# A change to a kernel

A Trainium2 kernel in Tile for eight cores. Each change is traced through the code before it is run; then its result is given, and at the end why.

## The inputs

From the reference program:

~~~python
kernel_name = 'mk_decoder_preln_d1_seqx_r4_aaf2dd'
~~~

The reference program's inputs, by name, type and shape, before any split over the cores:

~~~text
x: bfloat16 [4, 512, 512]
ctx_2048: bfloat16 [4, 512, 512]
L0_attn_W_qkv: bfloat16 [512, 1536]
L0_attn_W_out: bfloat16 [512, 512]
L0_attn_b_out: bfloat16 [512]
L0_xattn_Wq: bfloat16 [512, 512]
L0_xattn_Wk: bfloat16 [512, 512]
L0_xattn_Wv: bfloat16 [512, 512]
L0_ffn_router_weight: bfloat16 [512, 64]
L0_ffn_gate_proj: bfloat16 [64, 512, 192]
L0_ffn_up_proj: bfloat16 [64, 512, 192]
L0_ffn_down_proj: bfloat16 [64, 192, 512]
~~~

## The kernel

This version passes the check below.

~~~python
import numpy as np
import ml_dtypes
import concourse.bass as bass
import concourse.tile as tile
from concourse import mybir
F32 = mybir.dt.float32
F16 = mybir.dt.float16
BF = mybir.dt.bfloat16
I32 = mybir.dt.int32
ALU = mybir.AluOpType
AF = mybir.ActivationFunctionType
AX = mybir.AxisListType
ALLC = ("core_a", "core_b", "hbm")
NEG = -60000.0
def input_shard_spec():
    return {
        "x": (("core_a", "core_b"), None, None),
        "ctx_2048": (("core_a", "core_b"), None, None),
        "L0_ffn_gate_proj": (ALLC, None, None),
        "L0_ffn_up_proj": (ALLC, None, None),
        "L0_ffn_down_proj": (ALLC, None, None),
    }
def _consts():
    p = np.arange(128)
    inv = 1.0 / 10000.0 ** (np.arange(0, 32, 2, dtype=np.float64) / 32)
    ang = np.repeat(np.arange(512)[None, :] * inv[:, None], 2, axis=0)
    cos = np.tile(np.cos(ang), (4, 1))
    sin = np.tile(np.sin(ang), (4, 1))
    own = p[:, None] >= p[None, :]
    prev = p[None, :] >= p[:, None]
    full = np.where(np.concatenate([prev, own], 1), 0.0, NEG)
    first = np.where(np.concatenate([np.zeros_like(prev), own], 1), 0.0, NEG)
    half = np.zeros((2, 128, 1024), np.float16)
    for h in range(2):
        pos = np.concatenate([np.arange(128, 256), np.arange(h * 256, h * 256 + 256)])
        half[h, :, 0:384] = cos[:, pos]
        half[h, :, 384:768] = sin[:, pos]
        half[h, :, 768:1024] = full if h else first
    rot = np.zeros((128, 128))
    ev = np.arange(0, 128, 2)
    rot[ev + 1, ev] = -1.0
    rot[ev, ev + 1] = 1.0
    strict = (p[:, None] < p[None, :]) * 1.0
    iota = np.tile(np.arange(16.0)[None], (128, 1))
    c16 = np.concatenate([np.eye(128), rot, full, strict, np.ones((128, 128)), iota, (p[None, :] % 16 == p[:, None]) * 1.0], 1).astype(np.float16)
    msk = (np.arange(8)[None, :] == (p[:, None] // 16)) * 1.0
    par = np.stack([((p // 16) % 2 == k) * 1.0 for k in range(2)], 1)
    tokv = (np.arange(16)[None, :] * 128 + p[:, None]) - 2047.0
    dummy = 2048.0 + np.arange(2)[None, :] * 128 + p[:, None]
    eps = np.tile(np.array([[1e-5, 1e-6]]), (128, 1))
    c32 = np.concatenate([msk, par, tokv, dummy, eps], 1).astype(np.float32)
    return half, c16, c32, np.eye(128).astype(ml_dtypes.bfloat16)
def kernel(tc: tile.TileContext, ins: dict, outs: list) -> None:
    nc = tc.nc
    groups = [list(range(8))]
    half_np, c16_np, c32_np, ib_np = _consts()
    half_d = nc.inline_tensor(half_np, name="k_half")
    c16_d = nc.inline_tensor(c16_np, name="k_c16")
    c32_d = nc.inline_tensor(c32_np, name="k_c32")
    ib_d = nc.inline_tensor(ib_np, name="k_ib")
    XA = nc.dram_tensor("xa_all", [2048, 512], F16)
    OB = nc.dram_tensor("ob_all", [2048, 512], BF)
    PC = nc.dram_tensor("pc_part", [2304, 512], BF)
    x_d, ctx_d = ins["x"], ins["ctx_2048"]
    pid = nc.sync.partition_id()
    half = nc.sync.snap(pid % 2)
    with (
        tc.sbuf_pool(name="const", bufs=1) as C,
        tc.sbuf_pool(name="work", bufs=2) as W,
        tc.sbuf_pool(name="exps", bufs=4) as X,
        tc.sbuf_pool(name="gath", bufs=2) as GP,
        tc.psum_pool(name="psc", bufs=2) as PS,
        tc.psum_pool(name="pmm", bufs=2) as PM,
        tc.psum_pool(name="pav", bufs=2) as PA,
    ):
        nc.scalar.preload_act_table_set("natural_log_exp_and_others")
        xs = C.tile([128, 3, 512], BF, name="xs")
        nc.sync.dma_start(out=xs[:, 1:3, :], in_=x_d[0, bass.ds(half * 256, 256), :].rearrange("(t p) d -> p t d", p=128))
        nc.sync.dma_start(out=xs[:, 0, :], in_=x_d[0, 128:256, :])
        c32 = C.tile([128, c32_np.shape[1]], F32, name="c32")
        nc.scalar.dma_start(out=c32[:], in_=c32_d[:, :])
        c16 = C.tile([128, c16_np.shape[1]], F16, name="c16")
        nc.scalar.dma_start(out=c16[:], in_=c16_d[:, :])
        ib = C.tile([128, 128], BF, name="ib")
        nc.scalar.dma_start(out=ib[:], in_=ib_d[:, :])
        wqkv = C.tile([128, 4, 1536], BF, name="slot_wqkv")
        wq_src = ins["L0_attn_W_qkv"][:, :].rearrange("(k p) f -> p k f", p=128)
        hc_t = C.tile([128, 1024], F16, name="hc_t")
        raw = C.tile([128, 4, 4, 512], BF, name="slot_raw")
        ctx = raw[:, 3]
        wraw = {"Wk": raw[:, 0], "Wv": raw[:, 1], "Wq": raw[:, 2]}
        def load_raw(nm):
            nc.scalar.dma_start(out=wraw[nm], in_=ins["L0_xattn_" + nm][:, :].rearrange("(t p) d -> p t d", p=128))
        nc.sync.dma_start(out=wqkv[:, :, 0:384], in_=wq_src[:, :, 0:384])
        nc.sync.dma_start(out=hc_t[:], in_=half_d[bass.ds(half, 1), :, :].rearrange("o p f -> (o p) f"))
        nc.scalar.dma_start(out=ctx, in_=ctx_d[0, :, :].rearrange("(t p) d -> p t d", p=128))
        nc.sync.dma_start(out=wqkv[:, :, 384:768], in_=wq_src[:, :, 384:768])
        load_raw("Wk")
        nc.sync.dma_start(out=wqkv[:, :, 768:1152], in_=wq_src[:, :, 768:1152])
        nc.sync.dma_start(out=wqkv[:, :, 1152:1536], in_=wq_src[:, :, 1152:1536])
        load_raw("Wv")
        load_raw("Wq")
        bout = C.tile([128, 512], BF, name="bout")
        nc.scalar.dma_start(out=bout[:], in_=ins["L0_attn_b_out"][:].partition_broadcast(128))
        wout = C.tile([128, 4, 512], BF, name="wout")
        nc.sync.dma_start(out=wout[:], in_=ins["L0_attn_W_out"][:, :].rearrange("(t p) d -> p t d", p=128))
        wr = C.tile([128, 4, 64], BF, name="wr")
        nc.sync.dma_start(out=wr[:], in_=ins["L0_ffn_router_weight"][:, :].rearrange("(t p) d -> p t d", p=128))
        wg = C.tile([128, 8, 4, 192], BF, name="wg")
        for e in range(8):
            nc.sync.dma_start(out=wg[:, e], in_=ins["L0_ffn_gate_proj"][e].rearrange("(p k) i -> p k i", k=4))
        zt = C.tile([128, 512], BF, name="zt")
        nc.gpsimd.memset(zt[:], 0.0)
        nc.gpsimd.tensor_tensor(zt[:, 0:8], zt[:, 0:8], zt[:, 8:16], ALU.add)
        nc.sync.dma_start(out=PC[:, :].rearrange("(a p) d -> p a d", p=128), in_=zt[:].unsqueeze(1).to_broadcast([128, 18, 512]))
        idf = c16[:, 0:128]
        rotm = c16[:, 128:256]
        mask1 = c16[:, 256:512]
        strict = c16[:, 512:640]
        ones = c16[:, 640:768]
        iota = c16[:, 768:784]
        rep16 = c16[0:16, 784:912]
        msk8 = c32[:, 0:8]
        parm = c32[:, 8:10]
        tokv = c32[:, 10:26]
        dummy = c32[:, 26:28]
        eps5 = c32[:, 28:29]
        eps6 = c32[:, 29:30]
        cosT = hc_t[:, 0:384]
        sinT = hc_t[:, 384:768]
        mask0 = hc_t[:, 768:1024]
        def rsqrt(dst, src, scale, eps):
            nc.scalar.activation(dst, src, AF.Ln, bias=eps, scale=scale)
            nc.scalar.activation(dst, dst, AF.Exp, scale=-0.5)
        def layernorm(dst, src):
            st = W.tile([128, 6], F32, name="ln_st")
            mv = W.tile([128, 2], F32, name="ln_mv")
            rs = W.tile([128, 1], F32, name="ln_rs")
            nc.vector.bn_stats(st[:], src)
            nc.vector.bn_aggr(mv[:], st[:])
            rsqrt(rs[:], mv[:, 1:2], 1.0, eps5)
            nc.vector.tensor_scalar(dst, src, mv[:, 0:1], rs[:], ALU.subtract, ALU.mult)
        xnT = C.tile([128, 4, 384], F16, name="xnT")
        for t in (1, 2, 0):
            xn = W.tile([128, 512], F16, name="xn")
            layernorm(xn[:], xs[:, t, :])
            pt = PM.tile([128, 4, 128], F16, name="mm")
            for k in range(4):
                nc.tensor.transpose(pt[:, k, :], xn[:, k * 128:(k + 1) * 128], idf)
            nc.vector.tensor_copy(xnT[:, :, t * 128:(t + 1) * 128], pt[:])
        xres = C.tile([128, 2, 512], F32, name="xres")
        for t in range(2):
            nc.gpsimd.tensor_tensor(xres[:, t, :], xs[:, 1 + t, :], bout[:], ALU.add)
        wv3 = wqkv[:].rearrange("p k (f c) -> p k f c", c=3)
        qT = C.tile([128, 4, 256], F16, name="qT")
        kT = C.tile([128, 4, 384], F16, name="kT")
        def qkv_units():
            for hc in range(4):
                for c, n0, dst in ((0, 128, qT), (1, 0, kT)):
                    n = 384 - n0
                    pq = PM.tile([128, n], F32, name="mm")
                    for k in range(4):
                        nc.tensor.matmul(pq[:], lhsT=wv3[:, k, hc * 128:(hc + 1) * 128, c], rhs=xnT[:, k, n0:384], start=(k == 0), stop=(k == 3))
                    qs = W.tile([128, n], F16, name="rp_s%d" % c)
                    nc.scalar.copy(qs[:], pq[:])
                    pr = PA.tile([128, n], F32, name="av")
                    nc.tensor.matmul(pr[:], lhsT=rotm, rhs=qs[:], start=True, stop=True)
                    t1 = W.tile([128, n], F16, name="rp_1%d" % c)
                    t2 = W.tile([128, n], F16, name="rp_2%d" % c)
                    nc.gpsimd.tensor_tensor(t1[:], qs[:], cosT[:, n0:384], ALU.mult)
                    nc.vector.tensor_tensor(t2[:], pr[:], sinT[:, n0:384], ALU.mult)
                    nc.vector.tensor_tensor(dst[:, hc, :], t1[:], t2[:], ALU.add)
                    yield
            for t in range(3):
                pv = PM.tile([128, 512], F32, name="mm")
                for k in range(4):
                    nc.tensor.matmul(pv[:], lhsT=xnT[:, k, t * 128:(t + 1) * 128], rhs=wv3[:, k, :, 2], start=(k == 0), stop=(k == 3))
                nc.scalar.copy(vS[:, t, :, 0:32], pv[:].rearrange("p (h d) -> p h d", d=32))
                yield
        vS = C.tile([128, 3, 16, 33], F16, name="vS")
        nc.gpsimd.memset(vS[:, :, :, 32:33], 1.0)
        def load_wu():
            wu = C.tile([128, 8, 4, 192], BF, name="slot_wqkv")
            for e in range(8):
                nc.sync.dma_start(out=wu[:, e], in_=ins["L0_ffn_up_proj"][e].rearrange("(p k) i -> p k i", k=4))
            return wu
        wT = C.tile([128, 4, 4, 512], BF, name="slot_wT")
        def transposed(src, idx):
            dst = wT[:, idx]
            for i2 in range(2):
                pt = PS.tile([128, 2, 4, 128], BF, name="sc")
                for ii in range(2):
                    for o in range(4):
                        i = i2 * 2 + ii
                        nc.tensor.transpose(pt[:, ii, o, :], src[:, o, i * 128:(i + 1) * 128], ib[:])
                (nc.scalar.copy if i2 else nc.vector.tensor_copy)(dst[:, i2 * 2:i2 * 2 + 2, :], pt[:].rearrange("p a o f -> p a (o f)"))
                yield
        def self_attention(qb, x1):
            mask = mask1 if qb else mask0
            o = W.tile([128, 512], F16, name="sa_o")
            for hp in range(2):
                av = PA.tile([128, 8, 33], F32, name="av")
                for gp in range(2):
                    sc = PS.tile([128, 2, 2, 256], F32, name="sc")
                    for gi in range(2):
                        nc.tensor.matmul(sc[:, gi], lhsT=idf, rhs=mask.unsqueeze(1).to_broadcast([128, 2, 256]), start=True, stop=False)
                    for gi in range(2):
                        g = gp * 2 + gi
                        for hi in range(2):
                            hc = hp * 2 + hi
                            nc.tensor.matmul(sc[:, gi, hi, :], lhsT=qT[32 * g:32 * g + 32, hc, qb * 128:qb * 128 + 128], rhs=kT[32 * g:32 * g + 32, hc, qb * 128:qb * 128 + 256], start=False, stop=(hi == 1))
                    nm = W.tile([128, 4], F32, name="sa_nm")
                    scv = sc[:].rearrange("p g h k -> p (g h) k")
                    nc.vector.tensor_reduce(nm[:], scv, axis=AX.X, op=ALU.max)
                    scale = 1.0 / np.sqrt(32.0)
                    nc.vector.tensor_scalar(nm[:], nm[:], -scale, None, ALU.mult)
                    pe = W.tile([128, 4, 256], F16, name="sa_p")
                    for j in range(4):
                        nc.scalar.activation(pe[:, j, :], scv[:, j, :], AF.Exp, bias=nm[:, j:j + 1], scale=scale)
                    pt = PM.tile([128, 8, 128], F16, name="mm")
                    for j in range(8):
                        nc.tensor.transpose(pt[:, j, :], pe[:, j // 2, (j % 2) * 128:(j % 2) * 128 + 128], idf)
                    pT = W.tile([128, 8, 128], F16, name="sa_pT")
                    nc.vector.tensor_copy(pT[:], pt[:])
                    for gi in range(2):
                        for hi in range(2):
                            hh = hi * 4 + gp * 2 + gi
                            head = hp * 8 + hh
                            for b in range(2):
                                nc.tensor.matmul(av[:, hh, :], lhsT=pT[:, (gi * 2 + hi) * 2 + b, :], rhs=vS[:, qb + b, head, :], start=(b == 0), stop=(b == 1))
                    yield
                rc = W.tile([128, 8, 1], F32, name="sa_rc")
                nc.vector.reciprocal(rc[:], av[:, :, 32:33])
                nc.vector.tensor_tensor(o[:, hp * 256:hp * 256 + 256].rearrange("p (h d) -> p h d", d=32), av[:, :, 0:32], rc[:].to_broadcast([128, 8, 32]), ALU.mult)
            pt = PM.tile([128, 4, 128], F16, name="mm")
            for k in range(4):
                nc.tensor.transpose(pt[:, k, :], o[:, k * 128:(k + 1) * 128], idf)
            oT = W.tile([128, 4, 128], F16, name="sa_oT")
            nc.vector.tensor_copy(oT[:], pt[:])
            pp = PM.tile([128, 512], F32, name="mm")
            for k in range(4):
                nc.tensor.matmul(pp[:], lhsT=oT[:, k, :], rhs=wout[:, k, :], start=(k == 0), stop=(k == 3))
            nc.vector.tensor_tensor(x1, pp[:], xres[:, qb, :], ALU.add)
            yield
        def xq(qb, x1, qx):
            xn = W.tile([128, 512], F16, name="xn")
            layernorm(xn[:], x1)
            pt = PM.tile([128, 4, 128], F16, name="mm")
            for k in range(4):
                nc.tensor.transpose(pt[:, k, :], xn[:, k * 128:(k + 1) * 128], idf)
            xT = W.tile([128, 4, 128], F16, name="x2T")
            nc.vector.tensor_copy(xT[:], pt[:])
            yield
            pq = PM.tile([128, 512], F32, name="mm")
            for k in range(4):
                nc.tensor.matmul(pq[:], lhsT=xT[:, k, :], rhs=wqT[:, k, :], start=(k == 0), stop=(k == 3))
            yield
            sq = W.tile([128, 512], F32, name="xq_sq")
            nc.scalar.activation(sq[:], pq[:], AF.Square)
            ss = W.tile([128, 32], F32, name="xq_ss")
            nc.vector.tensor_reduce(ss[:], sq[:].rearrange("p (h d) -> p h d", d=16), axis=AX.X, op=ALU.add)
            rsqrt(ss[:], ss[:], 1.0 / 16, eps6)
            qh = W.tile([128, 512], F16, name="xq_h")
            nc.vector.tensor_tensor(qh[:].rearrange("p (h d) -> p h d", d=16), pq[:].rearrange("p (h d) -> p h d", d=16), ss[:].unsqueeze(2).to_broadcast([128, 32, 16]), ALU.mult)
            pt = PM.tile([128, 4, 128], F16, name="mm")
            for k in range(4):
                nc.tensor.transpose(pt[:, k, :], qh[:, k * 128:(k + 1) * 128], idf)
            for par in range(2):
                nc.vector.tensor_scalar(qx[:, :, par, :], pt[:], parm[:, par:par + 1], None, ALU.mult)
            yield
        kx = C.tile([128, 4, 512], F16, name="kx")
        vx = C.tile([128, 4, 32, 17], F16, name="vx")
        nc.gpsimd.memset(vx[:, :, :, 16:17], 1.0)
        ctxT = wT[:, 0]
        wkvT = [wT[:, 1], wT[:, 2]]
        wqT = wT[:, 3]
        def ctx_units():
            yield from transposed(ctx, 0)
            yield from transposed(wraw["Wk"], 1)
            yield from transposed(wraw["Wv"], 2)
            for t in range(4):
                yield from ctx_tile(t)
            yield from transposed(wraw["Wq"], 3)
        def ctx_tile(t):
            kh = W.tile([128, 512], F16, name="kh")
            for r in range(2):
                pk = PS.tile([128, 512], F32, name="sc")
                for k in range(4):
                    nc.tensor.matmul(pk[:], lhsT=ctxT[:, k, t * 128:(t + 1) * 128], rhs=wkvT[r][:, k, :], start=(k == 0), stop=(k == 3))
                pkv = pk[:].rearrange("p (h d c) -> p h d c", d=16, c=2)
                sq = W.tile([128, 16, 16], F32, name="kx_sq")
                nc.scalar.activation(sq[:], pkv[:, :, :, 0], AF.Square)
                ss = W.tile([128, 16], F32, name="kx_ss")
                nc.vector.tensor_reduce(ss[:], sq[:], axis=AX.X, op=ALU.add)
                rsqrt(ss[:], ss[:], 1.0 / 16, eps6)
                nc.vector.tensor_tensor(kh[:, r * 256:r * 256 + 256].rearrange("p (h d) -> p h d", d=16), pkv[:, :, :, 0], ss[:].unsqueeze(2).to_broadcast([128, 16, 16]), ALU.mult)
                nc.scalar.copy(vx[:, t, r * 16:r * 16 + 16, 0:16], pkv[:, :, :, 1])
                yield
            pt = PS.tile([128, 4, 128], F16, name="sc")
            for k in range(4):
                nc.tensor.transpose(pt[:, k, :], kh[:, k * 128:(k + 1) * 128], idf)
            nc.vector.tensor_copy(kx[:, :, t * 128:(t + 1) * 128], pt[:])
            yield
        def xattention(qb, qx, x1, x2):
            for f in range(4):
                av = PA.tile([128, 8, 17], F32, name="av")
                for gp in range(2):
                    ex = []
                    for cp in range(2):
                        sc = PS.tile([128, 2, 2, 256], F32, name="sc")
                        for gi in range(2):
                            g = gp * 2 + gi
                            for ci in range(2):
                                c = cp * 2 + ci
                                nc.tensor.matmul(sc[:, gi, ci, :], lhsT=kx[32 * g:32 * g + 32, f, c * 128:c * 128 + 128], rhs=qx[32 * g:32 * g + 32, f, :, :], start=True, stop=True)
                        e = X.tile([128, 2, 2, 2, 128], F16, name="ex")
                        nc.scalar.activation(e[:].rearrange("p a b c q -> p (a b c q)"), sc[:].rearrange("p a b q -> p (a b q)"), AF.Exp, scale=0.25)
                        ex.append(e)
                        yield
                    for gi in range(2):
                        for par in range(2):
                            hh = (gp * 2 + gi) * 2 + par
                            for c in range(4):
                                nc.tensor.matmul(av[:, hh, :], lhsT=ex[c // 2][:, gi, c % 2, par, :], rhs=vx[:, c, f * 8 + hh, :], start=(c == 0), stop=(c == 3))
                rc = W.tile([128, 8, 1], F32, name="xa_rc")
                nc.vector.reciprocal(rc[:], av[:, :, 16:17])
                t = W.tile([128, 8, 16], F32, name="xa_t")
                nc.vector.tensor_tensor(t[:], av[:, :, 0:16], rc[:].to_broadcast([128, 8, 16]), ALU.mult)
                nc.gpsimd.tensor_tensor(x2[:, f * 128:(f + 1) * 128], x1[:, f * 128:(f + 1) * 128], t[:].rearrange("p h d -> p (h d)"), ALU.add)
                yield
        def route(qb, xn3):
            pt = PM.tile([128, 4, 128], F16, name="mm")
            for k in range(4):
                nc.tensor.transpose(pt[:, k, :], xn3[:, k * 128:(k + 1) * 128], idf)
            xT = W.tile([128, 4, 128], F16, name="x2T")
            nc.vector.tensor_copy(xT[:], pt[:])
            pl = PM.tile([128, 64], F32, name="mm")
            for k in range(4):
                nc.tensor.matmul(pl[:], lhsT=xT[:, k, :], rhs=wr[:, k, :], start=(k == 0), stop=(k == 3))
            lg = W.tile([128, 64], F32, name="r_lg")
            nc.vector.tensor_copy(lg[:], pl[:])
            m8 = W.tile([128, 8], F32, name="r_m8")
            nc.vector.max(m8[:], lg[:])
            n0 = W.tile([128, 1], F32, name="r_n0")
            nc.vector.tensor_scalar(n0[:], m8[:, 0:1], -1.0, None, ALU.mult)
            e8 = W.tile([128, 8], F32, name="r_e8")
            s8 = W.tile([128, 1], F32, name="r_s8")
            nc.scalar.activation(e8[:], m8[:], AF.Exp, bias=n0[:], accum_out=s8[:])
            ea = W.tile([128, 64], F32, name="r_ea")
            nc.scalar.activation(ea[:], lg[:], AF.Exp, bias=n0[:])
            lr = W.tile([128, 64], F32, name="r_lr")
            nc.vector.match_replace(lr[:], m8[:], lg[:], -3.0e38)
            sel = W.tile([128, 64], F32, name="r_sel")
            nc.vector.tensor_tensor(sel[:], lr[:], lg[:], ALU.not_equal)
            rs = W.tile([128, 1], F32, name="r_rs")
            nc.vector.reciprocal(rs[:], s8[:])
            nc.vector.tensor_scalar(ea[:], ea[:], rs[:], 1e-30, ALU.mult, ALU.max)
            gt = C.tile([128, 64], F32, name="r_g%d" % qb)
            nc.vector.tensor_tensor(gt[:], ea[:], sel[:], ALU.mult)
            return gt
        GA = C.tile([128, 8, 2, 8], F32, name="GA")
        AA = C.tile([128, 8, 2, 512], BF, name="AA")
        XAv = XA[:, :].rearrange("(r b p) d -> r b p d", r=8, b=2)
        with tc.collective(replica_groups=groups, shared_outs=[GA[:], AA[:], OB[:], XA[:, :]], sems=6) as cc:
            s_x0, s_x1, s_g0, s_g1, s_a, s_o = cc.sems
            x1s = [xres[:, b, :] for b in range(2)]
            x2s = x1s
            incs = [None, None]
            qxs = [C.tile([128, 4, 2, 128], F16, name="qx%d" % b) for b in range(2)]
            def head(qb):
                yield from self_attention(qb, x1s[qb])
                yield from xq(qb, x1s[qb], qxs[qb])
            def tail(qb):
                xn3 = C.tile([128, 512], F16, name="xn3_%d" % qb)
                layernorm(xn3[:], x2s[qb])
                ix = cc.remote_dma_broadcast_einops(XAv[:, qb], xn3[:], remote_sem=(s_x0, s_x1)[qb], repeat="R p f -> S R p f")
                yield
                gt = route(qb, xn3)
                ig = cc.remote_dma_broadcast_einops(GA[:, :, qb, :], gt[:].rearrange("p (s e) -> p s e", s=8), remote_sem=(s_g0, s_g1)[qb], rearrange="R p S e -> S p R e")
                incs[qb] = (ix, ig)
                yield
            def run(*streams):
                live = list(streams)
                while live:
                    for st, n in list(live):
                        for _ in range(n):
                            if next(st, StopIteration) is StopIteration:
                                live.remove((st, n))
                                break
            run((qkv_units(), 1), (ctx_units(), 1))
            wu = load_wu()
            h1 = head(1)
            def first(it, n):
                for _ in range(n):
                    next(it)
                    yield
            run((head(0), 1))
            run((xattention(0, qxs[0], x1s[0], x2s[0]), 2), (h1, 1))
            run((xattention(1, qxs[1], x1s[1], x2s[1]), 2), (tail(0), 1))
            run((tail(1), 1))
            for qb in range(2):
                cc.wait_inc((s_g0, s_g1)[qb], incs[qb][1], acquire=[GA[:]])
                cc.wait_inc((s_x0, s_x1)[qb], incs[qb][0], acquire=[XA[:, :]])
            wd = C.tile([96, 8, 2, 512], BF, name="slot_wT")
            for e in range(8):
                nc.sync.dma_start(out=wd[:, e], in_=ins["L0_ffn_down_proj"][e].rearrange("(c p) d -> p c d", p=96))
            gav = GA[:].rearrange("p r b e -> p (r b) e")
            sel = C.tile([128, 16, 8], F16, name="sel")
            nc.vector.tensor_scalar(sel[:], gav, 0.0, None, ALU.is_gt)
            wgt = C.tile([128, 16, 8], F16, name="wgt")
            nc.gpsimd.tensor_copy(wgt[:], gav)
            tkv = C.tile([128, 16, 8], F16, name="tkv")
            nc.gpsimd.tensor_tensor(tkv[:], sel[:], tokv.unsqueeze(2).to_broadcast([128, 16, 8]), ALU.mult)
            pp = PM.tile([128, 16, 8], F32, name="mm")
            nc.tensor.matmul(pp[:], lhsT=strict, rhs=sel[:], start=True, stop=False)
            for j in range(15):
                n = 15 - j
                nc.tensor.matmul(pp[:, j + 1:16, :], lhsT=ones, rhs=sel[:, j:j + 1, :].to_broadcast([128, n, 8]), start=False, stop=(j == 14))
            pi = C.tile([128, 128], I32, name="pi")
            nc.vector.tensor_copy(pi[:], pp[:].rearrange("p j e -> p (j e)"))
            hii = C.tile([128, 128], I32, name="hii")
            nc.vector.tensor_scalar(hii[:], pi[:], 4, None, ALU.logical_shift_right)
            loi = C.tile([128, 128], I32, name="loi")
            nc.vector.tensor_scalar(loi[:], pi[:], 15, None, ALU.bitwise_and)
            hif = C.tile([128, 128], F16, name="hif")
            nc.vector.tensor_copy(hif[:], hii[:])
            lof = C.tile([128, 128], F16, name="lof")
            nc.vector.tensor_copy(lof[:], loi[:])
            iob = iota.unsqueeze(1).to_broadcast([128, 128, 16])
            oh = C.tile([128, 4, 128, 16], F16, name="slot_raw")
            ohl = oh[:, 0]
            nc.vector.tensor_tensor(ohl, lof[:].unsqueeze(2).to_broadcast([128, 128, 16]), iob, ALU.is_equal)
            ohh = oh[:, 1]
            nc.vector.tensor_tensor(ohh, hif[:].unsqueeze(2).to_broadcast([128, 128, 16]), iob, ALU.is_equal)
            rr = oh[:, 2:4]
            nc.vector.tensor_tensor(rr[:, 0], ohh, tkv[:].rearrange("p j e -> p (j e)").unsqueeze(2).to_broadcast([128, 128, 16]), ALU.mult)
            nc.vector.tensor_tensor(rr[:, 1], ohh, wgt[:].rearrange("p j e -> p (j e)").unsqueeze(2).to_broadcast([128, 128, 16]), ALU.mult)
            pt16 = PM.tile([16, 8, 2, 16], F32, name="mm")
            for e in range(8):
                for j in range(16):
                    nc.tensor.matmul(pt16[:, e], lhsT=ohl[:, j * 8 + e, :], rhs=rr[:, :, j * 8 + e, :], start=(j == 0), stop=(j == 15))
            t16 = C.tile([16, 256], F16, name="t16")
            nc.vector.tensor_copy(t16[:], pt16[:].rearrange("p e t h -> p (e t h)"))
            pw = PM.tile([128, 8, 2, 16], F32, name="mm")
            nc.tensor.matmul(pw[:].rearrange("p e t h -> p (e t h)"), lhsT=rep16, rhs=t16[:], start=True, stop=True)
            tw = C.tile([128, 32, 8], F32, name="tw")
            nc.vector.tensor_tensor(tw[:], pw[:].rearrange("p e t (h a) -> p (e t h) a", a=8), msk8.unsqueeze(1).to_broadcast([128, 32, 8]), ALU.mult)
            slots = C.tile([128, 8, 2, 2], F32, name="slots")
            nc.vector.tensor_reduce(slots[:].rearrange("p e t h -> p (e t h)"), tw[:], axis=AX.X, op=ALU.add)
            gidx = C.tile([128, 8, 2], I32, name="gidx")
            tokf = C.tile([128, 8, 2], F32, name="tokf")
            nc.vector.tensor_scalar(tokf[:], slots[:, :, 0, :], 2047.0, None, ALU.add)
            nc.vector.tensor_copy(gidx[:], tokf[:])
            val = C.tile([128, 8, 2], F32, name="val")
            nc.vector.tensor_scalar(val[:], slots[:, :, 1, :], 0.0, None, ALU.is_gt)
            dm = dummy.unsqueeze(1).to_broadcast([128, 8, 2])
            nc.vector.tensor_tensor(tokf[:], tokf[:], dm, ALU.subtract)
            nc.vector.tensor_tensor(tokf[:], tokf[:], val[:], ALU.mult)
            sidx = C.tile([128, 8, 2], I32, name="sidx")
            nc.vector.tensor_tensor(sidx[:], tokf[:], dm, ALU.add)
            def gather(e):
                xe = GP.tile([128, 2, 512], F16, name="xe")
                for h in range(2):
                    nc.gpsimd.indirect_dma_start(out=xe[:, h, :], out_offset=None, in_=XA[:, :], in_offset=bass.IndirectOffsetOnAxis(ap=gidx[:, e, h:h + 1], axis=0))
                return xe
            prev = []
            for e in range(8):
                xe = gather(e)
                pt = PM.tile([128, 4, 2, 128], F16, name="mm")
                for h in range(2):
                    xv = xe[:, h, :].rearrange("p (d k) -> p k d", k=4)
                    for k in range(4):
                        nc.tensor.transpose(pt[:, k, h, :], xv[:, k, :], idf)
                xeT = GP.tile([128, 4, 256], F16, name="xeT")
                nc.vector.tensor_copy(xeT[:], pt[:].rearrange("p k h s -> p k (h s)"))
                gu = PS.tile([128, 2, 2, 256], F32, name="sc")
                for w, ws in ((0, wg), (1, wu)):
                    for c in range(2):
                        for k in range(4):
                            nc.tensor.matmul(gu[0:96, w, c, :], lhsT=ws[:, e, k, c * 96:(c + 1) * 96], rhs=xeT[:, k, :], start=(k == 0), stop=(k == 3))
                sg = GP.tile([96, 2, 256], F32, name="sg")
                nc.scalar.activation(sg[:], gu[0:96, 0], AF.Silu)
                hT = GP.tile([96, 2, 256], BF, name="hT")
                nc.vector.tensor_tensor(hT[:], sg[:], gu[0:96, 1], ALU.mult)
                cur = []
                for h in range(2):
                    py = PA.tile([128, 512], F32, name="av")
                    for c in range(2):
                        nc.tensor.matmul(py[:], lhsT=hT[:, c, h * 128:(h + 1) * 128], rhs=wd[:, e, c, :], start=(c == 0), stop=(c == 1))
                    yt = GP.tile([128, 512], BF, name="yt%d" % h)
                    if h == 0:
                        nc.scalar.mul(yt[:], py[:], slots[:, e, 1, h:h + 1])
                    else:
                        nc.vector.tensor_scalar(yt[:], py[:], slots[:, e, 1, h:h + 1], None, ALU.mult)
                    i = nc.gpsimd.indirect_dma_start(out=PC[:, :], out_offset=bass.IndirectOffsetOnAxis(ap=sidx[:, e, h:h + 1], axis=0), in_=yt[:], in_offset=None, compute_op=ALU.add)
                    if cur:
                        tc.declare_no_dep(i.ins, cur[0].ins, reason="slots of one expert are distinct tokens")
                    cur.append(i)
            ia = cc.remote_dma_broadcast_einops(AA[:], PC[0:2048, :].rearrange("(s b p) d -> s p b d", s=8, b=2), remote_sem=s_a, rearrange="R S p b d -> S p R b d")
            cc.wait_inc(s_a, ia, acquire=[AA[:]])
            fin = C.tile([128, 2, 512], BF, name="fin")
            for b in range(2):
                pf = PM.tile([128, 512], F32, name="mm")
                for r in range(8):
                    nc.tensor.matmul(pf[:], lhsT=ib[:], rhs=AA[:, r, b, :], start=(r == 0), stop=(r == 7))
                nc.vector.tensor_tensor(fin[:, b, :], pf[:], x2s[b], ALU.add)
            io = cc.remote_dma_broadcast_einops(OB[:, :].rearrange("(r b p) d -> r p b d", r=8, b=2), fin[:], remote_sem=s_o, repeat="R p b d -> S R p b d")
            cc.wait_inc(s_o, io, acquire=[OB[:, :]])
        outv = outs[0][:, :, :].rearrange("n s d -> (n s) d")
        for q in range(4):
            nc.sync.dma_start(out=outv[q * 512:(q + 1) * 512], in_=OB[q * 512:(q + 1) * 512])
~~~

## The check

Each version is built for the chip and then run in the instruction-level simulator with its race detector on. The run must end, and the outputs must be finite and agree with the reference within bounds. A version can fail by a data race, a semaphore race, a deadlock, NaN or inf, wrong values, a read of memory that it has not written, or a refusal by the build. The simulator fills memory that was never written with NaN and refuses most reads of bytes that still belong to an earlier tile. Tile gives a tile its slot at its first write; tiles of one tag take their slots in the order in which the code first writes them, while other ready work may be reordered; a deadlock over slots is found when the kernel is built.

## Change 1, to the kernel above

~~~diff
--- before.py
+++ after.py
@@ -47,8 +47,7 @@
     par = np.stack([((p // 16) % 2 == k) * 1.0 for k in range(2)], 1)
     tokv = (np.arange(16)[None, :] * 128 + p[:, None]) - 2047.0
     dummy = 2048.0 + np.arange(2)[None, :] * 128 + p[:, None]
-    eps = np.tile(np.array([[1e-5, 1e-6]]), (128, 1))
-    c32 = np.concatenate([msk, par, tokv, dummy, eps], 1).astype(np.float32)
+    c32 = np.concatenate([msk, par, tokv, dummy], 1).astype(np.float32)
     return half, c16, c32, np.eye(128).astype(ml_dtypes.bfloat16)
 def kernel(tc: tile.TileContext, ins: dict, outs: list) -> None:
     nc = tc.nc
@@ -124,8 +123,11 @@
         parm = c32[:, 8:10]
         tokv = c32[:, 10:26]
         dummy = c32[:, 26:28]
-        eps5 = c32[:, 28:29]
-        eps6 = c32[:, 29:30]
+        epst = C.tile([128, 2], F32, name="epst")
+        nc.vector.memset(epst[:, 0:1], 1e-5)
+        nc.vector.memset(epst[:, 1:2], 1e-6)
+        eps5 = epst[:, 0:1]
+        eps6 = epst[:, 1:2]
         cosT = hc_t[:, 0:384]
         sinT = hc_t[:, 384:768]
         mask0 = hc_t[:, 768:1024]
@@ -198,36 +200,30 @@
         def self_attention(qb, x1):
             mask = mask1 if qb else mask0
             o = W.tile([128, 512], F16, name="sa_o")
+            scale = 1.0 / np.sqrt(32.0)
             for hp in range(2):
                 av = PA.tile([128, 8, 33], F32, name="av")
-                for gp in range(2):
-                    sc = PS.tile([128, 2, 2, 256], F32, name="sc")
-                    for gi in range(2):
-                        nc.tensor.matmul(sc[:, gi], lhsT=idf, rhs=mask.unsqueeze(1).to_broadcast([128, 2, 256]), start=True, stop=False)
-                    for gi in range(2):
-                        g = gp * 2 + gi
-                        for hi in range(2):
-                            hc = hp * 2 + hi
-                            nc.tensor.matmul(sc[:, gi, hi, :], lhsT=qT[32 * g:32 * g + 32, hc, qb * 128:qb * 128 + 128], rhs=kT[32 * g:32 * g + 32, hc, qb * 128:qb * 128 + 256], start=False, stop=(hi == 1))
-                    nm = W.tile([128, 4], F32, name="sa_nm")
-                    scv = sc[:].rearrange("p g h k -> p (g h) k")
-                    nc.vector.tensor_reduce(nm[:], scv, axis=AX.X, op=ALU.max)
-                    scale = 1.0 / np.sqrt(32.0)
-                    nc.vector.tensor_scalar(nm[:], nm[:], -scale, None, ALU.mult)
-                    pe = W.tile([128, 4, 256], F16, name="sa_p")
+                for g in range(4):
+                    sc = PM.tile([128, 2, 256], F32, name="mm")
+                    ms = W.tile([128, 2, 256], F32, name="sa_ms")
+                    nm = W.tile([128, 2], F32, name="sa_nm")
+                    pe = W.tile([128, 2, 256], F16, name="sa_p")
+                    for hi in range(2):
+                        hc = hp * 2 + hi
+                        nc.tensor.matmul(sc[:, hi, :], lhsT=qT[32 * g:32 * g + 32, hc, qb * 128:qb * 128 + 128], rhs=kT[32 * g:32 * g + 32, hc, qb * 128:qb * 128 + 256], start=True, stop=True)
+                    for hi in range(2):
+                        nc.vector.tensor_tensor_reduce(out=ms[:, hi, :], in0=sc[:, hi, :], in1=mask, scale=-scale, scalar=3.0e38, op0=ALU.add, op1=ALU.min, accum_out=nm[:, hi:hi + 1])
+                        nc.scalar.activation(pe[:, hi, :], ms[:, hi, :], AF.Exp, bias=nm[:, hi:hi + 1], scale=-1.0)
+                    yield
+                    pt = PM.tile([128, 4, 128], F16, name="mm")
                     for j in range(4):
-                        nc.scalar.activation(pe[:, j, :], scv[:, j, :], AF.Exp, bias=nm[:, j:j + 1], scale=scale)
-                    pt = PM.tile([128, 8, 128], F16, name="mm")
-                    for j in range(8):
                         nc.tensor.transpose(pt[:, j, :], pe[:, j // 2, (j % 2) * 128:(j % 2) * 128 + 128], idf)
-                    pT = W.tile([128, 8, 128], F16, name="sa_pT")
+                    pT = W.tile([128, 4, 128], F16, name="sa_pT")
                     nc.vector.tensor_copy(pT[:], pt[:])
-                    for gi in range(2):
-                        for hi in range(2):
-                            hh = hi * 4 + gp * 2 + gi
-                            head = hp * 8 + hh
-                            for b in range(2):
-                                nc.tensor.matmul(av[:, hh, :], lhsT=pT[:, (gi * 2 + hi) * 2 + b, :], rhs=vS[:, qb + b, head, :], start=(b == 0), stop=(b == 1))
+                    for hi in range(2):
+                        hh = hi * 4 + g
+                        for b in range(2):
+                            nc.tensor.matmul(av[:, hh, :], lhsT=pT[:, hi * 2 + b, :], rhs=vS[:, qb + b, hp * 8 + hh, :], start=(b == 0), stop=(b == 1))
                     yield
                 rc = W.tile([128, 8, 1], F32, name="sa_rc")
                 nc.vector.reciprocal(rc[:], av[:, :, 32:33])
@@ -278,24 +274,24 @@
             yield from transposed(ctx, 0)
             yield from transposed(wraw["Wk"], 1)
             yield from transposed(wraw["Wv"], 2)
+            yield from transposed(wraw["Wq"], 3)
             for t in range(4):
                 yield from ctx_tile(t)
-            yield from transposed(wraw["Wq"], 3)
         def ctx_tile(t):
             kh = W.tile([128, 512], F16, name="kh")
+            pk = PS.tile([128, 2, 512], F32, name="sc")
             for r in range(2):
-                pk = PS.tile([128, 512], F32, name="sc")
                 for k in range(4):
-                    nc.tensor.matmul(pk[:], lhsT=ctxT[:, k, t * 128:(t + 1) * 128], rhs=wkvT[r][:, k, :], start=(k == 0), stop=(k == 3))
-                pkv = pk[:].rearrange("p (h d c) -> p h d c", d=16, c=2)
-                sq = W.tile([128, 16, 16], F32, name="kx_sq")
-                nc.scalar.activation(sq[:], pkv[:, :, :, 0], AF.Square)
-                ss = W.tile([128, 16], F32, name="kx_ss")
-                nc.vector.tensor_reduce(ss[:], sq[:], axis=AX.X, op=ALU.add)
-                rsqrt(ss[:], ss[:], 1.0 / 16, eps6)
-                nc.vector.tensor_tensor(kh[:, r * 256:r * 256 + 256].rearrange("p (h d) -> p h d", d=16), pkv[:, :, :, 0], ss[:].unsqueeze(2).to_broadcast([128, 16, 16]), ALU.mult)
-                nc.scalar.copy(vx[:, t, r * 16:r * 16 + 16, 0:16], pkv[:, :, :, 1])
-                yield
+                    nc.tensor.matmul(pk[:, r], lhsT=ctxT[:, k, t * 128:(t + 1) * 128], rhs=wkvT[r][:, k, :], start=(k == 0), stop=(k == 3))
+            pkv = pk[:].rearrange("p r (h d c) -> p (r h) d c", d=16, c=2)
+            sq = W.tile([128, 32, 16], F32, name="kx_sq")
+            nc.scalar.activation(sq[:], pkv[:, :, :, 0], AF.Square)
+            ss = W.tile([128, 32], F32, name="kx_ss")
+            nc.vector.tensor_reduce(ss[:], sq[:], axis=AX.X, op=ALU.add)
+            rsqrt(ss[:], ss[:], 1.0 / 16, eps6)
+            nc.vector.tensor_tensor(kh[:].rearrange("p (h d) -> p h d", d=16), pkv[:, :, :, 0], ss[:].unsqueeze(2).to_broadcast([128, 32, 16]), ALU.mult)
+            nc.scalar.copy(vx[:, t, :, 0:16], pkv[:, :, :, 1])
+            yield
             pt = PS.tile([128, 4, 128], F16, name="sc")
             for k in range(4):
                 nc.tensor.transpose(pt[:, k, :], kh[:, k * 128:(k + 1) * 128], idf)
@@ -387,15 +383,12 @@
                             if next(st, StopIteration) is StopIteration:
                                 live.remove((st, n))
                                 break
-            run((qkv_units(), 1), (ctx_units(), 1))
+            def lead():
+                yield from qkv_units()
+                yield from head(0)
+            run((lead(), 2), (ctx_units(), 1))
             wu = load_wu()
-            h1 = head(1)
-            def first(it, n):
-                for _ in range(n):
-                    next(it)
-                    yield
-            run((head(0), 1))
-            run((xattention(0, qxs[0], x1s[0], x2s[0]), 2), (h1, 1))
+            run((xattention(0, qxs[0], x1s[0], x2s[0]), 1), (head(1), 1))
             run((xattention(1, qxs[1], x1s[1], x2s[1]), 2), (tail(0), 1))
             run((tail(1), 1))
             for qb in range(2):
~~~

### Trace

1. The diff, in order.
 - `_consts`: `c32` loses its two eps columns.
 - `epst`: a new [128,2] F32 tile in pool C, filled by two `nc.vector.memset`; `eps5` and `eps6` point into it.
 - `self_attention`: one group g per trip instead of a pair. `sc` moves from PS tag "sc" to PM tag "mm". The mask is added by `tensor_tensor_reduce` instead of an identity matmul. New tile `sa_ms`; `sa_p` and `sa_pT` are halved.
 - `ctx_units`: the Wq transpose moves before the `ctx_tile` loop.
 - `ctx_tile`: one two-bank `pk` covers both r; the statistics run once over 32 heads.
 - Schedule: `lead` chains `qkv_units` and `head(0)` beside `ctx_units`; `head(1)` runs beside `xattention(0)` at 1:1.

2. Constants. The remaining `c32` width is 8+2+16+2 = 28. The loaded tile takes `c32_np.shape[1]`, also 28, and the slices end at `dummy = c32[:, 26:28]`. No slice reaches column 28 any more. `epst` is written on all 128 partitions before `rsqrt` first uses it as `bias=eps`. A [128,1] F32 SBUF operand is a legal bias. Every use of `eps5` and `eps6` follows the memsets, so this closes.

3. Head mapping. The old index was `hh = hi * 4 + gp * 2 + gi` with `g = gp * 2 + gi`. The new one is `hh = hi * 4 + g`, and the V head is `hp * 8 + hh`, as before. For hp=1, g=3, hi=1: hc=3, partitions 96:128, hh=7, head 15. `pe` is [128,2,256], and transposes j=0..3 fill `pt[:, j]` from head j//2, block j%2. The product reads `pT[:, hi * 2 + b, :]`, so hi=1, b=0 reads j=2, which is head 1, block 0. The indices agree.

4. Score bank. `sc` [128,2,256] F32 is 2048 bytes, one PSUM bank. Question: does the second `start=True` harm the first half? The Trainium skill's PSUM page says that the clear affects bits over the bank, not data. The hi=0 group is a single matmul with `stop=True`, so nothing accumulates afterwards. Both matmuls of a trip use the same row tile 32g, so different row tiles do not write one bank together.
 - Can VectorE read half 0 while TensorE writes half 1? Both matmuls precede the reductions in code, and Tile orders accesses by two engines to one bank. Data and collision both close.

5. The mask operand. `in0=sc[:, hi, :]` is PSUM F32 and `in1=mask` is SBUF F16, both [128,256]. That is one PSUM tensor input, within the VectorE limit. Both inputs start at partition 0. The output `ms` and the accumulator `nm` are F32 in SBUF, so no low-precision accumulation arises. `mask0` and `mask1` come from `hc_t` and `c16`, loaded beforehand.

6. The arithmetic. With the natural reading, `ms = (sc + mask) * (-scale)`, accumulated with min from 3.0e38. The bias is then nm = min(ms) = -scale·max(score+mask). The activation gives exp(-ms + nm) = exp(scale·(score - max)), which is what the old form gave. A masked element has ms near 60000/5.657 = 10607, so exp gives 0. The row maximum gives exponent 0, so the row sum is at least 1.
 - Each row keeps an unmasked key: `own` holds its diagonal. -60000 is exact in F16 (a multiple of 32).
 - If `scale` were applied to in0 before op0, min would pick masked entries and the result would be wrong. The Trainium skill does not say how this builder orders scale; the signs chosen fit the first reading. This stays an open point of legality and semantics.

7. `av` accumulation. Each (hi, b) pair runs b=0 with start and b=1 with stop before the next head begins in the same bank. No group stays open across another's clear. `rc` reads columns after all eight heads are done. This closes.

8. `ctx_tile`. `pk` [128,2,512] F32 is 4096 bytes, exactly the size of the "sc" slot that `xattention` uses. Each r fills one bank, with its own start at k=0. The view `"p r (h d c) -> p (r h) d c"` has r stride 512 and h count 16 with stride 32, so (r h) merges to 32 steps of 32. Head r*16+h therefore lands at `kh` column (r*16+h)*16, the old `r * 256` offset, and at `vx[:, t, r*16+h]`. For r=1, h=0 that is column 256 and head 16. `ss` is [128,32] and its broadcast is [128,32,16]. Shapes and meaning match.

9. Does `xq(0)` read `wqT` before it is written? `qkv_units` yields 8+3 = 11 times. `self_attention` yields 2·8+1 = 17 times. The first xq unit is 29, and its q matmul is in unit 30. At two units per round that is round 15. `ctx_units` at one per round needs 8 units for four transposes, so Wq is complete in round 8. The write comes first.
 - The lead's first attention unit is 12, after `vS`, `qT` and `kT` are complete.
 - `ctx_units` has 8+8 = 16 units and finishes in the first `run`, so `kx` and `vx` are written before `xattention(0)`. `qxs[0]` comes from lead unit 31, also inside that run.

10. PM slots (2). In the first run only `lead` uses "mm", as `ctx_units` takes PS. Order: sc, pt, sc, pt. The third tile needs the first released, and its reader, the reduction, is earlier in code. In `xq`, `pq` is last read by the instruction that writes `qh`, before the transposes of `qh` write `pt`: the two slots suffice. In the second run only `head(1)` uses "mm". This closes.

11. PA slots (2). Question: can `xattention(0)` and `head(1)` lock each other? Attention's `av` is first written in unit 2 and read out in unit 9. Cross attention writes its first in unit 3, reads it in unit 5, and writes the second in unit 8. At round 8 attention's `av` and the new one are live; the first cross one has been released. Slots come from a free pool, so the old attention tile need not be the one reused. Neither stream ever has more than one live `av`. No cycle is found.

12. PS slots. In the first run only context work uses them: `pk` is released by its reads before the yield, then the `kh` transpose takes one. In the second run only cross attention does.

13. Reused slots in C. `load_wu` follows the run containing every `wqkv` reader. `wd` takes "slot_wT" after `xq(1)` has read `wqT` in the second run. `oh` takes "slot_raw" after all transposes. Each waits for readers that are earlier in code.

14. Space. `sa_ms` adds 4 KiB over two buffers and `kx_sq` adds 2 KiB; `sa_p` and `sa_pT` each give back 2 KiB. Net growth is about 2 KiB, on a total near 187 KB against roughly 208 KiB. PSUM stays at 4+2+2 = 8 banks.

15. Removed pieces. `first` had no caller in the printed code, and `h1` is replaced by `head(1)` directly. `run` receives generators as before. The collectives and their semaphores are unchanged: `tail(0)` and `tail(1)` still issue their broadcasts in order.

16. Weighing. No slot, order, range or bank fault follows from the printed lines. The riskiest new access is `tensor_tensor_reduce` reading PSUM with its fused scale and min. Its operands are legal by step 5, and `bias=nm[:, hi:hi + 1], scale=-1.0` completes the softmax. What remains is that instruction's exact builder contract. The forecast is a pass.

Verdict before the run: it passes the check (chance of passing: 77 in 100).

### Result

The version passed the check.

## Why change 1 passed

A near version read memory that it had not written, or went out of bounds:

~~~text
concourse.bass_interp.WorkerFailure: Worker process crashed during simulation: 1 (exit code 1), 2 (exit code 1), 3 (exit code 1), 4 (exit code 1), 5 (exit code 1), 6 (exit code 1), 7 (exit code 1), 8 (exit code 1)
Worker 1 raised RuntimeError: Attempt to read data for sbuf tensor slot_wT_214 (id: 36) accessed memory that's uninitialized
(The other workers' errors are in this exception's `raised`, and on stderr.)
~~~

From that version to this one:

~~~diff
--- before.py
+++ after.py
@@ -275,7 +275,7 @@
             yield from transposed(wraw["Wk"], 1)
             yield from transposed(wraw["Wv"], 2)
+            yield from transposed(wraw["Wq"], 3)
             for t in range(4):
                 yield from ctx_tile(t)
-            yield from transposed(wraw["Wq"], 3)
         def ctx_tile(t):
             kh = W.tile([128, 512], F16, name="kh")
~~~

The place most likely to break is the read of `wqT` in `xq`: `lead` now runs `head(0)` inside the same `run` that fills `wT`.

`run` takes two lead units, then one context unit, per round. `qkv_units` yields 11 times and `self_attention` 17, so the matmul with `rhs=wqT[:, k, :]` is in lead unit 30, round 15. In this version `yield from transposed(wraw["Wq"], 3)` stands before the `ctx_tile` loop. The four transposes take 8 units, so `wT[:, 3]` is written by round 8, ahead of the read in code order.

In the near version that line follows the loop. Wq is then context units 15 and 16, after 6 transpose units and 8 tile units. Round 15 runs lead units 29 and 30 first, so the matmul is issued before either write. Its message names `slot_wT` as uninitialized. Of the writes to `slot_wT`, the moved line changes only when `wT[:, 3]` is written, and the matmul in `xq` is the only reader of that part, so the failing read is this matmul.

The rule comes from the code and the message: dependencies follow the order in which instructions are traced, and a read traced before its writer has nothing to wait for. The original kernel ended the whole context `run` before `head(0)`, so its late Wq transpose was safe.

On a chip. No chip run of this version is shown, and a pass in the simulator leaves that open.

The trace in hindsight. The forecast was right. Step 9 decided it: its counts of 11, 17, unit 30, round 15 and round 8 all recount correctly, and they are the counts on which the near version turns. Step 6 left open how `scale` enters `tensor_tensor_reduce`; the pass settles that the fused form gives right values in the simulator. Step 11 relied on slots coming from a free pool; the pass shows that no slot cycle arose. Step 16 named `tensor_tensor_reduce` as the riskiest access, while the near run failed at the `wqT` order that step 9 had closed.

To carry over. When a change interleaves generators that were run one after the other, count the yields up to each shared tile's write and read at the given rates, and check that the write is traced in an earlier turn.
